# A change to a kernel

A Trainium2 kernel in raw Bass. Each change is traced through the code before it is run; then its result is given, and at the end why.

## The inputs

From the reference program:

~~~python
kernel_name = 'mk_conv_preact_d2_conv_nchw512_r4_75d9f8'
~~~

The reference program's inputs, by name, type and shape:

~~~text
x: float32 [32, 128, 28, 28]
L0_conv_weight: float32 [128, 128, 3, 3]
L0_conv_bias: float32 [128]
L0_conv_mask_weight: float32 [128]
L0_conv_filter: float32 [128, 1]
L1_conv_ln_w: float32 [128]
L1_conv_ln_b: float32 [128]
L1_conv_q_w: float32 [128, 128]
L1_conv_k_w: float32 [128, 128]
L1_conv_v_w: float32 [128, 128]
L1_conv_o_w: float32 [128, 128]
L1_conv_W1: float32 [8, 16, 16]
L1_conv_b1: float32 [8, 1, 16]
L1_conv_ttt_ln_w: float32 [8, 16]
L1_conv_ttt_ln_b: float32 [8, 16]
L1_conv_lr_w: float32 [8, 1, 128]
L1_conv_lr_b: float32 [8, 1, 1]
L1_conv_tok_idx_delta: float32 [16]
L1_conv_post_w: float32 [128]
L1_conv_post_b: float32 [128]
~~~

## The kernel

This version passes the check below. Parts that the changes do not touch are left out, as marked.

~~~python
from contextlib import ExitStack
import numpy as np
import concourse.bass as bass
from concourse import mybir
ALU = mybir.AluOpType
ACT = mybir.ActivationFunctionType
AX = mybir.AxisListType
F32 = mybir.dt.float32
F16 = mybir.dt.float16
B, C, H, W = 32, 128, 28, 28
HW = H * W
PH, PW = H + 2, W + 2
GN_CH = 4
NH, HD, CS = 8, 16, 16
GB = 8
NG = B // GB
NCH = HW // CS
NSLOT = NCH * NG
TURN = 2
ROWS = 14
HALF = ROWS * W
# ... lines 22 to 25 left out
PROJ = 3 * C + NH
V_BIAS, V_MW, V_FILT, V_LNW, V_LNB, V_PW, V_PB = range(7)
NVEC = 7
R_G, R_B, R_LRB, R_DELTA = 0, C, 2 * C, 2 * C + NH
NROW = 2 * C + NH + CS
class Steps:
    def __init__(self, sem, names):
        self.sem, self.names = sem, names.split()
    def count(self, name, slot, back=0):
        k = len(self.names)
        if isinstance(slot, tuple):
            reg, mul, add = slot
            return reg * (mul * k) + ((add - back) * k + self.names.index(name) + 1)
        return (slot - back) * k + self.names.index(name) + 1
class Step:
    def __init__(self, sem):
        self.sem = sem
    def count(self, slot, back=0):
        if isinstance(slot, tuple):
# ... lines 45 to 50 stand in the diff
    return (slot[0], slot[1], slot[2] + d) if isinstance(slot, tuple) else slot + d
def phase(slot, m):
    return (slot[2] if isinstance(slot, tuple) else slot) % m
def exists(slot, n):
    return isinstance(slot, tuple) or 0 <= slot < n
def program(nc, x, convw, vecs, wqkvl, wo, rows, w1b1, gmat, ramp, ident, causal, blk, invtok, rope, out):
    ctx = ExitStack()
    with ctx:
        def sb(name, shape, dt=F32):
            return ctx.enter_context(nc.sbuf_tensor(name, shape, dt))
        def sem(name):
            return ctx.enter_context(nc.semaphore(name))
        def steps(name, names):
            return Steps(sem(name), names)
        def step(name):
            return Step(sem(name + "_done"))
        xres = sb("xres", [C, B, HW])
# ... lines 68 to 74 left out
        ident16 = sb("ident16", [128, 128], F16)
        blk_s = sb("blk_s", [128, 128])
        blk16 = sb("blk16", [128, 128], F16)
        causal_s = sb("causal_s", [128, CS])
        invtok_s = sb("invtok_s", [128, CS])
        rope_s = sb("rope_s", [128, 2, NCH, HD])
# ... lines 81 to 83 left out
        mv1 = sb("mv1", [C, 2, 2])
        mean_off = sb("mean_off", [C, B])
        cmb = sb("cmb", [C, B])
        gstd = sb("gstd", [C, B])
        gscale = sb("gscale", [C, B])
        gshift = sb("gshift", [C, B])
# ... lines 90 to 97 stand in the diff
        pad = (qt[:, :, :, :, :, :].rearrange("p a b c d e -> p (a b c d e)")[:, 0:4 * PH * PW]
               .rearrange("c (a k i j) -> c a k i j", a=2, k=2, j=PW))
        rc = sb("rc", [C, 2, H])
        rcw = sb("rcw", [C, 2, H])
        cen = sb("cen", [C, 8])
        ab = sb("ab", [C, 2, 2, H])
        wb = sb("wb", [128, NG, 2 * C])
        wb16 = sb("wb16", [128, NG, 2, 2 * C], F16)
        wmean = sb("wmean", [128, 2 * NH])
        tok = sb("tok", [128, CS])
        cmask = sb("cmask", [128, CS])
        fold = sb("fold", [128, CS])
        fold16 = sb("fold16", [128, CS], F16)
        nlnb = sb("nlnb", [128, C])
        ones = sb("ones", [1, 128])
        nlrb = sb("nlrb", [128, NH])
        g2 = sb("g2", [128, C])
        econst = sb("econst", [128, NH])
# ... lines 116 to 118 left out
        lst = sb("lst", [128, 2, 6])
        lmv = sb("lmv", [128, 2, 5])
        rope_a = sb("rope_a", [128, 2, 2 * C])
        rope_b = sb("rope_b", [128, 2, 2 * C])
        qk = sb("qk", [128, 4, 2 * C])
        u = sb("u", [128, 4, C])
# ... lines 125 to 133 stand in the diff
        m16 = sb("m16", [128, 2, 2, NH, 128], F16)
        xm = (m16[:, :, :, :, :].rearrange("p a b c d -> p (a b c d)").bitcast(F32)[:, 0:2 * HW]
              .rearrange("p (a n) -> p a n", a=2))
        zsq = sb("zsq", [128, C])
        zs = sb("zs", [128, 5, NH])
        xh = sb("xh", [128, C])
        xg = sb("xg", [128, C])
        gp = sb("gp", [128, 2, C])
        m12 = sb("m12", [128, 2, NH])
# ... lines 143 to 145 left out
        gr16 = sb("gr16", [128, 2, C], F16)
        osq = sb("osq", [128, C])
        osm = sb("osm", [128, 3, NH])
# ... lines 149 to 159 left out
        p_proj, p_norm, p_kt, p_qt, p_m = bank("p_proj"), bank("p_norm"), bank("p_kt", F16), bank("p_qt", F16), bank("p_m")
        p_z = [bank("p_z0"), bank("p_z1")]
        p_out = bank("p_out")
        p_conv = [[p_proj, p_norm], [p_m, p_z[0]]]
        p_gn = p_z[1]
        s_x = sem("x_loaded")
        s_first = [sem(f"x_pair_{k}_loaded") for k in range(GB // 2)]
        s_small = sem("tables_loaded")
        s_convw = sem("conv_weights_loaded")
# ... lines 169 to 174 stand in the diff
        gn_p = steps("group_norm_means", "mean var")
        gn_s = steps("group_norm_root", "root")
        cv_g = steps("image_normalised", "gx bias")
        cv_s = steps("conv_scalar", "relu high")
        cv_v = steps("conv_mask_vector", "rows cols weigh moment total floor inv ratio magic round dist absd row_part col_part masked")
        cv_p = steps("conv_pool", "mask lo")
# ... lines 181 to 193 left out
        ln_affine_done = step("ln_affine")
        project_done = step("project")
        rope_cos_done = step("rope_cos")
        rope_sin_lo_done = step("rope_sin_lo")
        rope_sin_hi_done = step("rope_sin_hi")
        rate_logit_done = step("rate_logit")
# ... lines 200 to 207 stand in the diff
        target_done = step("target")
        qk_high_done = step("qk_high")
        k_transposed_done = [step("k_transposed_0"), step("k_transposed_1")]
        q_transposed_done = [step("q_transposed_0"), step("q_transposed_1")]
        q_compact_done = step("q_compact")
        k_dot_q_done = step("k_dot_q")
# ... lines 214 to 222 left out
        state_grad_done = step("state_grad")
# ... lines 224 to 254 left out
        o_add_done = step("o_add")
# ... lines 256 to 264 left out
        def img(b):
            return b[0] * b[1] + b[2] if isinstance(b, tuple) else b
        def group_of(b):
            return (b[0], 1, 0) if isinstance(b, tuple) else b // GB
        def first_of_next(b):
            return b[0] * GB + GB if isinstance(b, tuple) else (b // GB + 1) * GB
        def next_group_image(b, k):
            return (b[0], GB, GB + k) if isinstance(b, tuple) else (b // GB + 1) * GB + k
        def one(n):
            return bass.ds(n, 1)
        def image_of(b):
            return xres[:, one(img(b)), :].rearrange("c o n -> c (o n)")
        s_apart = {}
        def apart(eng):
            if str(eng.engine) not in s_apart:
                s_apart[str(eng.engine)] = sem(f"waits_carried_{len(s_apart)}")
            eng.sem_inc(s_apart[str(eng.engine)], 1)
        def heads(ap):
            return ap.rearrange("p (h d) -> p h d", d=HD)
# ... lines 284 to 289 stand in the diff
            g = phase(slot, NG)
            if isinstance(slot, tuple):
                start = slot[0] * (TURN * CS) + (slot[2] // NG) * CS
            else:
                start = (slot // NG) * CS
            return xres[:, g * GB:(g + 1) * GB, bass.ds(start, CS)]
        LEAD, LAST = 4, 3
        def guard(step):
            return lambda s, *h: step(s, *h) if exists(s, NSLOT) else None
        def over_slots(eng, body):
            for s in range(-LEAD, TURN * NG):
                body(s)
            with eng.Fori(1, (NCH - 1) // TURN) as n:
                for g in range(TURN * NG):
                    body((n, TURN * NG, g))
            for s in range(NG * (NCH - 1), NSLOT + LAST):
                body(s)
        def over_images(eng, body):
            for b in range(GB):
                body(b, False)
            with eng.Fori(1, NG - 1) as q:
                for i in range(GB):
                    body((q, GB, i), False)
            for b in range(GB * (NG - 1), B):
                body(b, True)
        @block.sync
        def _(sp):
            for dst, src in ((vec, vecs), (gmat_s, gmat), (ramp_s, ramp)):
                sp.dma_start(dst[:, :], src).then_inc(s_small, 16)
            for k in range(GB // 2):
                sp.dma_start(xres[:, 2 * k:2 * k + 2, :], x[2 * k:2 * k + 2].rearrange("b c n -> c b n")).then_inc(s_first[k], 16)
            sp.dma_start(convw_s[:, :, :], convw.rearrange("c (t o) -> c t o", t=9)).then_inc(s_convw, 16)
            sp.wait_ge(s_small, FIRST_TABLES)
            for dst, src in ((row[:, :], rows), (wo_s[:, :], wo), (wqkvl_s[:, :], wqkvl), (ident_s[:, :], ident),
                             (blk_s[:, :], blk), (causal_s[:, :], causal), (invtok_s[:, :], invtok),
                             (rope_s[:, :, :, :], rope.rearrange("p (a n d) -> p a n d", a=2, d=HD)),
                             (w1b1_s[:, :, :], w1b1.rearrange("p (a c) -> p a c", a=2))):
                sp.dma_start(dst, src).then_inc(s_small, 16)
            for q in range(1, NG):
                if q > 1:
# ... lines 330 to 341 stand in the diff
            pool.memset(pad[:, :, :, :, :], 0.0).then_inc(s_pad, 1)
            pool.memset(eps_s[:, 0:1], 1e-5).then_inc(s_pad, 1)
            pool.memset(eps_s[:, 1:2], 1e-6).then_inc(s_pad, 1)
            pool.memset(eps_s[:, 2:3], 1e-6 * STATE_SCALE * STATE_SCALE).then_inc(s_pad, 1)
            pool.memset(econst[:, :], float(np.e)).then_inc(s_pad, 1)
            pool.memset(ones[:, :], 1.0).then_inc(s_pad, 1)
            def mask_sum(b):
                pool.wait_ge(cv_v.sem, cv_v.count("col_part", b))
                a = ab[:, phase(b, 2), 0, :].rearrange("p (i o) -> p i o", o=1).to_broadcast([C, H, W])
                c = ab[:, phase(b, 2), 1, :].rearrange("p (o j) -> p o j", o=1).to_broadcast([C, H, W])
                pool.tensor_tensor(mk[:, :].rearrange("p (i j) -> p i j", j=W), a, c, ALU.add).then_inc(cv_p.sem, 1)
            def relu_low(b):
                p = phase(b, 2)
# ... lines 355 to 360 stand in the diff
            def image(b, last):
                if exists(later(b, 2), B):
                    mask_sum(later(b, 2))
                    relu_low(later(b, 2))
            over_images(pool, image)
            @guard
# ... lines 367 to 373 left out
            def w_low(s):
                g = phase(s, 4)
                pool.wait_ge(w_high_done.sem, w_high_done.count(s))
                pool.tensor_tensor(wb16[:, g, 1, :], wb[:, g, :], wb16[:, g, 0, :], ALU.subtract).then_inc(w_low_done.sem, 1)
            @guard
            def q_bias(s):
# ... lines 380 to 382 left out
                pool.tensor_tensor(oqb[:, :], qk[:, phase(s, 4), 0:C], row[:, R_B:R_B + C], ALU.add).then_inc(q_bias_done.sem, 1)
# ... lines 384 to 388 left out
            def g_hat(s):
                pool.wait_ge(g_scaled_done.sem, g_scaled_done.count(s))
                pool.wait_ge(target_done.sem, target_done.count(s))
                pool.tensor_tensor(gp[:, 0, :], xg[:, :], u[:, phase(s, 4), :], ALU.add).then_inc(g_hat_done.sem, 1)
# ... lines 393 to 397 left out
            def g_both(s):
                pool.wait_ge(g_centre_done.sem, g_centre_done.count(s))
                pool.wait_ge(g_along_done.sem, g_along_done.count(s))
                pool.tensor_tensor(ge[:, 1, :], ge[:, 0, :], xm2[:, :], ALU.subtract).then_inc(g_both_done.sem, 1)
# ... lines 402 to 406 left out
            def o_sum_q(s):
# ... lines 408 to 410 left out
                pool.tensor_tensor(oo[:, :], ozg[:, :], oqb[:, :], ALU.add).then_inc(o_sum_q_done.sem, 1)
            @guard
            def rope_sum(s):
                pool.wait_ge(rope_sin_hi_done.sem, rope_sin_hi_done.count(s))
                if reaches(s, 4):
                    pool.wait_ge(q_bias_done.sem, q_bias_done.count(s, 4))
                if reaches(s, 4):
                    pool.wait_ge(qk_high_done.sem, qk_high_done.count(s, 4))
                pool.tensor_tensor(qk[:, phase(s, 4), :], rope_a[:, phase(s, 2), :], rope_b[:, phase(s, 2), :],
                                   ALU.add).then_inc(rope_sum_done.sem, 1)
            @guard
# ... lines 422 to 430 stand in the diff
                pool.tensor_tensor(lrt[:, phase(s, 2), 1, :], econst[:, :], lrt[:, phase(s, 2), 0, :],
                                   ALU.pow).then_inc(rate_exp_done.sem, 1)
            @guard
            def m_low(s):
                pool.wait_ge(m_high_done.sem, m_high_done.count(s))
                pool.wait_ge(m_mask_done.sem, m_mask_done.count(s))
                pool.tensor_tensor(mc16[:, phase(s, 2), 1, :], m32[:, :], mc16[:, phase(s, 2), 0, :],
                                   ALU.subtract).then_inc(m_low_done.sem, 1)
            @guard
            def xs_scale(s):
                g, p = phase(s, NG), phase(s, 2)
                dst = xs[:, p, :].rearrange("p (b t) -> p b t", t=CS)
                if not isinstance(s, tuple) and s == 0:
                    pool.wait_ge(gn_v.sem, gn_v.count("shift", NG))
# ... lines 445 to 447 left out
                pool.tensor_tensor(dst, chunk(s), gscale[:, g * GB:(g + 1) * GB].rearrange(
                    "p (b o) -> p b o", o=1).to_broadcast([C, GB, CS]), ALU.mult).then_inc(xs_scale_done.sem, 1)
            @guard
            def xs_shift(s):
                g, p = phase(s, NG), phase(s, 2)
                dst = xs[:, p, :].rearrange("p (b t) -> p b t", t=CS)
                pool.wait_ge(xs_scale_done.sem, xs_scale_done.count(s))
                pool.tensor_tensor(dst, dst, gshift[:, g * GB:(g + 1) * GB].rearrange(
                    "p (b o) -> p b o", o=1).to_broadcast([C, GB, CS]), ALU.add).then_inc(xs_shift_done.sem, 1)
            def slot(s):
# ... lines 458 to 472 left out
            over_slots(pool, slot)
        @block.scalar
        def _(act):
# ... lines 476 to 493 left out
            def relu(b):
# ... lines 495 to 499 left out
                act.activation(pad[:, phase(b, 2), 0, 1:H + 1, 1:W + 1],
                               xm[:, phase(b, 2), :].rearrange("p (i j) -> p i j", j=W), ACT.Copy).then_inc(cv_s.sem, 1)
            gn_root(0, 0, GB)
# ... lines 503 to 510 left out
            act.activation(convw16[:, 0, :, :], convw_s[:, :, :], ACT.Copy, scale=CONV_SCALE).then_inc(cw.sem, 1)
            relu(0)
            relu(1)
            def image(b, last):
                i = phase(b, GB)
# ... lines 516 to 518 left out
                    normalise(later(b, 3))
                    add_bias(later(b, 3))
                if i == 4 and not last:
                    gn_root(later(group_of(b), 1), first_of_next(b), GB)
                if exists(later(b, 2), B):
                    relu(later(b, 2))
# ... lines 525 to 530 stand in the diff
                act.wait_ge(w_step_done.sem, w_step_done.count(s))
                if reaches(s, 1):
                    act.wait_ge(o_sum_done.sem, o_sum_done.count(s, 1))
                act.activation(osq[:, :], p_z[phase(s, 2)][:, C:2 * C], ACT.Square).then_inc(o_square_done.sem, 1)
            @guard
            def z_square(s):
# ... lines 537 to 539 left out
            def o_root(s):
                act.wait_ge(o_sum_done.sem, o_sum_done.count(s))
                act.activation(osm[:, 1, :], osm[:, 0, :], ACT.Sqrt, bias=eps_s[:, 2:3], scale=1.0 / HD).then_inc(o_root_done.sem, 1)
            @guard
            def z_root(s):
                act.wait_ge(z_sum_done.sem, z_sum_done.count(s))
                act.activation(zs[:, 1, :], zs[:, 0, :], ACT.Sqrt, bias=eps_s[:, 2:3], scale=1.0 / HD).then_inc(z_root_done.sem, 1)
            @guard
            def w_high(s):
                act.wait_ge(w_step_done.sem, w_step_done.count(s))
                act.activation(wb16[:, phase(s, 4), 0, :], wb[:, phase(s, 4), :], ACT.Copy).then_inc(w_high_done.sem, 1)
            @guard
            def kt_copy(s, h):
# ... lines 553 to 555 left out
                act.activation(kt[:, phase(s, 2), h, :, :, :].rearrange("p a b c -> p (a b c)"), p_kt[:, :],
                               ACT.Copy).then_inc(kt_copy_done[h].sem, 1)
            @guard
            def qt_copy(s, h):
                act.wait_ge(q_transposed_done[h].sem, q_transposed_done[h].count(s))
                if reaches(s, 2):
                    act.wait_ge(state_out_done.sem, state_out_done.count(s, 2))
                act.activation(qt[:, phase(s, 2), h, :, :, :].rearrange("p a b c -> p (a b c)"), p_qt[:, :],
                               ACT.Copy).then_inc(qt_copy_done[h].sem, 1)
            @guard
# ... lines 566 to 574 stand in the diff
                if reaches(s, 2):
                    act.wait_ge(k_dot_q_done.sem, k_dot_q_done.count(s, 2))
                act.activation(qc[:, phase(s, 2), :, :, :].rearrange("p a h t -> p (a h t)"), p_m[:, C:3 * C],
                               ACT.Copy).then_inc(qc_copy_done.sem, 1)
            @guard
            def post_affine(s):
# ... lines 581 to 589 left out
            def g_high(s):
                act.wait_ge(g_rated_done.sem, g_rated_done.count(s))
                if reaches(s, 1):
                    act.wait_ge(state_grad_done.sem, state_grad_done.count(s, 1))
                act.activation(gr16[:, 0, :], gr[:, :], ACT.Copy).then_inc(g_high_done.sem, 1)
# ... lines 595 to 614 left out
            def m_high(s):
# ... lines 616 to 620 left out
                act.activation(mc16[:, phase(s, 2), 0, :], m32[:, :], ACT.Copy).then_inc(m_high_done.sem, 1)
            @guard
            def m_blocks_rest(s):
                act.wait_ge(m_low_done.sem, m_low_done.count(s))
                act.wait_ge(m_high_done.sem, m_high_done.count(s))
                if reaches(s, 2):
                    act.wait_ge(state_grad_done.sem, state_grad_done.count(s, 2))
                for b in range(M_SPLIT, GB):
                    last = act.activation(
                        m16[:, phase(s, 2), :, :, :].rearrange("p a h (b d) -> p (a h) b d", d=CS)[:, :, b, :],
                        mc16[:, phase(s, 2), :, :].rearrange("p a (h d) -> p (a h) d", d=CS), ACT.Copy,
                        scale=blk_s[:, b * CS:b * CS + 1])
# ... lines 633 to 640 left out
            def slot(s):
# ... lines 642 to 650 left out
                ln_root(later(s, 3))
                w_high(later(s, -3))
                post_norm(later(s, -3))
                g_high(later(s, -1))
                ln_norm(later(s, 3))
                z_square(s)
# ... lines 657 to 662 stand in the diff
        @block.vector
        def _(dve):
            def stats_half(b, h):
                if reaches(b, 1):
                    dve.wait_ge(bn1.sem, bn1.count("aggr", b, 1))
                apart(dve)
# ... lines 669 to 678 left out
            def gn_centre(i, first, n):
                cols = bass.ds(first, n)
                dve.wait_ge(gn_p.sem, gn_p.count("mean", i))
                dve.tensor_tensor(mean_off[:, cols], stat(first, n, 0), p_gn[:, 0:n], ALU.subtract).then_inc(gn_v.sem, 1)
                dve.wait_ge(gn_v.sem, gn_v.count("off", i))
                dve.tensor_tensor(cmb[:, cols], mean_off[:, cols], mean_off[:, cols], ALU.mult).then_inc(gn_v.sem, 1)
                dve.wait_ge(gn_v.sem, gn_v.count("sq", i))
                dve.tensor_tensor(cmb[:, cols], cmb[:, cols], stat(first, n, 1), ALU.add).then_inc(gn_v.sem, 1)
            def gn_scale(i, first, n):
                cols = bass.ds(first, n)
                dve.wait_ge(gn_s.sem, gn_s.count("root", i))
                apart(dve)
                dve.reciprocal(gscale[:, cols], gstd[:, cols]).then_inc(gn_v.sem, 1)
                dve.wait_ge(gn_v.sem, gn_v.count("scale", i))
                dve.scalar_tensor_tensor(out=gshift[:, cols], in0=p_gn[:, 0:n], scalar=-1.0, in1=gscale[:, cols],
# ... lines 694 to 697 left out
            def mask_sums(b):
# ... lines 699 to 702 left out
                dve.tensor_reduce(rc[:, 0, :], img2, AX.X, ALU.add).then_inc(cv_v.sem, 1)
                dve.tensor_reduce(rc[:, 1, :], img2.rearrange("c i j -> c j i"), AX.X, ALU.add).then_inc(cv_v.sem, 1)
            @when_image
            def mask_weigh(b):
                dve.wait_ge(cv_v.sem, cv_v.count("cols", b))
# ... lines 708 to 710 left out
            def mask_moment(b):
                dve.wait_ge(cv_v.sem, cv_v.count("weigh", b))
                dve.tensor_reduce(cen[:, 0:2], rcw[:, :, :], AX.X, ALU.add).then_inc(cv_v.sem, 1)
                dve.tensor_reduce(cen[:, 2:3], rc[:, 0, :], AX.X, ALU.add).then_inc(cv_v.sem, 1)
# ... lines 715 to 727 left out
            def mask_magic(b):
                dve.wait_ge(cv_v.sem, cv_v.count("ratio", b))
                dve.tensor_scalar(cen[:, 0:2], cen[:, 5:7], float(H), ROUND, ALU.min, ALU.add).then_inc(cv_v.sem, 1)
            @when_image
            def mask_round(b):
                dve.wait_ge(cv_v.sem, cv_v.count("magic", b))
                dve.tensor_scalar(cen[:, 5:7], cen[:, 0:2], ROUND, None, ALU.subtract).then_inc(cv_v.sem, 1)
            @when_image
            def mask_dist(b):
# ... lines 737 to 739 left out
                dve.tensor_tensor(ab[:, phase(b, 2), :, :], ramp_s[:, :].rearrange("c (a i) -> c a i", a=2),
                                  cen[:, 5:7].rearrange("c (a o) -> c a o", o=1).to_broadcast([C, 2, H]),
                                  ALU.subtract).then_inc(cv_v.sem, 1)
# ... lines 743 to 749 left out
            def mask_parts(b):
                p = phase(b, 2)
                dve.wait_ge(cv_v.sem, cv_v.count("absd", b))
                dve.tensor_scalar(ab[:, p, 0, :], ab[:, p, 0, :], mwn[:, 0:1], 1.0, ALU.mult, ALU.add).then_inc(cv_v.sem, 1)
# ... lines 754 to 762 left out
            def add_conv(b, h):
                dve.wait_ge(cv_t.sem, cv_t.count(f"half{h}", b))
                part = image_of(b)[:, h * HALF:(h + 1) * HALF]
                dve.scalar_tensor_tensor(out=part, in0=p_conv[phase(b, 2)][h][:, 0:HALF],
                                         scalar=1.0 / CONV_SCALE, in1=part,
                                         op0=ALU.mult, op1=ALU.add).then_inc(ev_v.sem, 1)
# ... lines 769 to 789 left out
            for b in range(GB):
# ... lines 791 to 796 left out
            gn_centre(0, 0, GB)
            gn_scale(0, 0, GB)
# ... lines 799 to 812 left out
            dve.scalar_tensor_tensor(out=convw16[:, 1, :, :], in0=convw_s[:, :, :], scalar=CONV_SCALE,
                                     in1=convw16[:, 0, :, :], op0=ALU.mult, op1=ALU.subtract).then_inc(cw.sem, 1)
# ... lines 815 to 820 left out
            prepared(dve.tensor_copy(ident16[:, :], ident_s[:, :]))
            prepared(dve.tensor_copy(blk16[:, :], blk_s[:, :]))
            prepared(dve.tensor_tensor(tok[:, :], invtok_s[:, :], row[:, R_DELTA:R_DELTA + CS], ALU.add))
            prepared(dve.tensor_scalar(tok[:, :], tok[:, :], 0.0, None, ALU.max))
            prepared(dve.tensor_tensor(cmask[:, :], causal_s[:, :], tok[:, :], ALU.mult))
            prepared(dve.tensor_reduce(fold[:, :], ident_s[:, :].rearrange("p (b t) -> p t b", t=CS), AX.X, ALU.add))
            prepared(dve.tensor_copy(fold16[:, :], fold[:, :]))
            prepared(dve.tensor_scalar(nlnb[:, :], row[:, R_B:R_B + C], -1.0, None, ALU.mult))
            prepared(dve.tensor_scalar(nlrb[:, :], row[:, R_LRB:R_LRB + NH], -1.0, None, ALU.mult))
            prepared(dve.tensor_tensor(g2[:, :], row[:, R_G:R_G + C], row[:, R_G:R_G + C], ALU.mult))
            w1f = w1b1_s[:, :, :].rearrange("p a c -> p (a c)")
            prepared(dve.tensor_reduce(wmean[:, :], heads(w1f), AX.X, ALU.add))
            prepared(dve.tensor_scalar(wmean[:, :], wmean[:, :], 1.0 / HD, None, ALU.mult))
            prepared(dve.tensor_tensor(heads(w1f), heads(w1f), over_dims(wmean[:, :]), ALU.subtract))
            for g in range(NG):
                prepared(dve.tensor_scalar(wb[:, g, :], w1f, STATE_SCALE, None, ALU.mult))
            prepared(dve.tensor_copy(wb16[:, :, 0, :], wb[:, :, :]))
            prepared(dve.tensor_tensor(wb16[:, :, 1, :], wb[:, :, :], wb16[:, :, 0, :], ALU.subtract))
            assert done[0] == N_PREP
            def image(b, last):
                i = phase(b, GB)
# ... lines 842 to 845 left out
                if ahead and i == 0:
                    dve.wait_ge(s_x, b[0] * 16 + 16 if isinstance(b, tuple) else (b // GB + 1) * 16)
# ... lines 848 to 874 left out
                if turn:
                    gn_centre(later(group_of(b), 1), first_of_next(b), GB)
# ... lines 877 to 883 left out
                if turn:
                    gn_scale(later(group_of(b), 1), first_of_next(b), GB)
            over_images(dve, image)
            sum_half(B - 1, 0)
            sum_half(B - 1, 1)
            sum_image(B - 1)
# ... lines 890 to 895 stand in the diff
                                         part.rearrange("p a (h o d) -> p (a h) o d", o=1, d=HD)
                                         .to_broadcast([128, 2 * NH, n, HD]),
# ... lines 898 to 920 stand in the diff
                dve.tensor_reduce(osm[:, 0, :], heads(osq[:, :]), AX.X, ALU.add).then_inc(o_sum_done.sem, 1)
            @guard
            def z_sum(s):
                dve.wait_ge(z_square_done.sem, z_square_done.count(s))
                dve.tensor_reduce(zs[:, 0, :], heads(zsq[:, :]), AX.X, ALU.add).then_inc(z_sum_done.sem, 1)
            @guard
# ... lines 927 to 930 left out
            def o_hat(s):
                dve.wait_ge(o_inverse_done.sem, o_inverse_done.count(s))
                dve.tensor_tensor(heads(ozh[:, :]), heads(p_z[phase(s, 2)][:, C:2 * C]), over_dims(osm[:, 2, :]),
# ... lines 934 to 939 left out
            def z_hat(s):
                dve.wait_ge(z_inverse_done.sem, z_inverse_done.count(s))
                dve.tensor_tensor(heads(xh[:, :]), heads(p_z[phase(s, 2)][:, 0:C]), over_dims(zs[:, 2, :]),
# ... lines 943 to 949 left out
            def rope_cos(s):
                p = phase(s, 2)
                n = one(chunk_no(s))
                a16 = p_proj[:, 0:2 * C].rearrange("p (h d) -> p h d", d=HD)
                cos = rope_s[:, 0, n, :].to_broadcast([128, 2 * NH, HD])
# ... lines 955 to 957 left out
                dve.tensor_tensor(heads(rope_a[:, p, :]), a16, cos, ALU.mult).then_inc(rope_cos_done.sem, 1)
            @guard
            def rope_sin_lo(s):
                p = phase(s, 2)
                n = one(chunk_no(s))
                a16 = p_proj[:, 0:2 * C].rearrange("p (h d) -> p h d", d=HD)
                dve.wait_ge(project_done.sem, project_done.count(s))
                lo, other = 0, 8
                dve.tensor_tensor(heads(rope_b[:, p, :])[:, :, lo:lo + 8], a16[:, :, other:other + 8],
                                  rope_s[:, 1, n, lo:lo + 8].to_broadcast([128, 2 * NH, 8]),
                                  ALU.mult).then_inc(rope_sin_lo_done.sem, 1)
            @guard
            def rope_sin_hi(s):
                p = phase(s, 2)
                n = one(chunk_no(s))
                a16 = p_proj[:, 0:2 * C].rearrange("p (h d) -> p h d", d=HD)
                lo, other = 8, 0
                dve.tensor_tensor(heads(rope_b[:, p, :])[:, :, lo:lo + 8], a16[:, :, other:other + 8],
                                  rope_s[:, 1, n, lo:lo + 8].to_broadcast([128, 2 * NH, 8]),
                                  ALU.mult).then_inc(rope_sin_hi_done.sem, 1)
            @guard
            def rate_logit(s):
# ... lines 980 to 982 left out
                dve.tensor_tensor(lrt[:, p, 0, :], nlrb[:, :], p_proj[:, 3 * C:PROJ], ALU.subtract).then_inc(rate_logit_done.sem, 1)
            @guard
            def g_means(s):
                dve.wait_ge(g_dot_done.sem, g_dot_done.count(s))
                dve.tensor_reduce(m12[:, 0:2, :].rearrange("p a h -> p (a h)"),
                                  heads(gp[:, :, :].rearrange("p a c -> p (a c)")), AX.X, ALU.add).then_inc(g_means_done.sem, 1)
# ... lines 989 to 1001 left out
            def g_along(s):
                dve.wait_ge(g_means_done.sem, g_means_done.count(s))
                dve.scalar_tensor_tensor(out=heads(xm2[:, :]), in0=heads(xh[:, :]), scalar=1.0 / HD,
                                         in1=over_dims(m12[:, 1, :]), op0=ALU.mult, op1=ALU.mult).then_inc(g_along_done.sem, 1)
            @guard
            def g_centre(s):
                dve.wait_ge(g_means_done.sem, g_means_done.count(s))
                dve.scalar_tensor_tensor(out=heads(ge[:, 0, :]), in0=over_dims(m12[:, 0, :]), scalar=-1.0 / HD,
                                         in1=heads(gp[:, 0, :]), op0=ALU.mult, op1=ALU.add).then_inc(g_centre_done.sem, 1)
            @guard
            def g_rated(s):
                dve.wait_ge(g_both_done.sem, g_both_done.count(s))
                dve.wait_ge(z_rate_done.sem, z_rate_done.count(s))
                dve.tensor_tensor(heads(gr[:, :]), heads(ge[:, 1, :]), over_dims(zs[:, 3, :]), ALU.mult).then_inc(g_rated_done.sem, 1)
            @guard
            def k_minus_v(s):
# ... lines 1018 to 1020 left out
                dve.tensor_tensor(ut[:, phase(s, 2), :], qk[:, phase(s, 4), C:2 * C], p_proj[:, 2 * C:3 * C],
                                  ALU.subtract).then_inc(k_minus_v_done.sem, 1)
# ... lines 1023 to 1033 left out
            def g_low(s):
                dve.wait_ge(g_high_done.sem, g_high_done.count(s))
                dve.wait_ge(g_rated_done.sem, g_rated_done.count(s))
                dve.tensor_tensor(gr16[:, 1, :], gr[:, :], gr16[:, 0, :], ALU.subtract).then_inc(g_low_done.sem, 1)
# ... lines 1038 to 1049 left out
            def m_mask(s):
# ... lines 1051 to 1053 left out
                dve.scalar_tensor_tensor(out=m32[:, :].rearrange("p (a c) -> p a c", c=CS),
                                         in0=p_m[:, 0:C].rearrange("p (a c) -> p a c", c=CS), scalar=1.0,
                                         in1=cmask[:, :].rearrange("p (o c) -> p o c", o=1).to_broadcast([128, NH, CS]),
                                         op0=ALU.add, op1=ALU.mult).then_inc(m_mask_done.sem, 1)
            @guard
            def rate_sum(s):
                p = phase(s, 2)
                dve.wait_ge(rate_exp_done.sem, rate_exp_done.count(s))
                dve.tensor_scalar(lrt[:, p, 2, :], lrt[:, p, 1, :], 1.0, -HD / STATE_SCALE ** 2, ALU.add,
# ... lines 1063 to 1078 left out
            def o_add(s):
                dve.wait_ge(out_project_done.sem, out_project_done.count(s))
                dve.tensor_tensor(chunk(s), p_out[:, 128:256].rearrange("p (b t) -> p b t", t=CS), chunk(s),
                                  ALU.add).then_inc(o_add_done.sem, 1)
            @guard
            def m_blocks(s):
                dve.wait_ge(m_low_done.sem, m_low_done.count(s))
                dve.wait_ge(m_high_done.sem, m_high_done.count(s))
                if reaches(s, 2):
                    dve.wait_ge(state_grad_done.sem, state_grad_done.count(s, 2))
                spread(m16[:, phase(s, 2), :, :, :], mc16[:, phase(s, 2), :, :], M_SPLIT).then_inc(m_blocks_done.sem, 1)
            def slot(s):
# ... lines 1091 to 1102 left out
                post_inverse(later(s, -2))
                o_add(later(s, -3))
                post_offset(later(s, -2))
                ln_inverse(later(s, 4))
                g_rated(s)
                ln_offset(later(s, 4))
# ... lines 1109 to 1115 stand in the diff
                z_hat(later(s, 1))
# ... lines 1117 to 1123 stand in the diff
            over_slots(dve, slot)
        @block.tensor
        def _(pe):
            def gn_mean(i, first, n):
                pe.matmul(p_gn[:, 0:n], gmat_s[:, :], mv[:, bass.ds(first, n), 0:1].rearrange("c n o -> c (n o)"),
                          start=True, stop=True).then_inc(gn_p.sem, 1)
# ... lines 1130 to 1134 left out
            def conv(b, h):
# ... lines 1136 to 1140 left out
                for t in range(9):
                    r, c = h * ROWS + t // 3, t % 3
                    for j, (w, a) in enumerate(HL):
                        mm = pe.matmul(p_conv[p][h][:, 0:HALF].rearrange("o (i j) -> o i j", j=W), convw16[:, w, t, :],
                                       pad[:, p, a, r:r + ROWS, c:c + W], start=(t == 0 and j == 0), stop=(t == 8 and j == 2))
                mm.then_inc(cv_t.sem, 1)
            pe.wait_ge(s_small, FIRST_TABLES)
            pe.wait_ge(bn1.sem, bn1.count("aggr", GB - 1))
            gn_mean(0, 0, GB)
            gn_var(0, 0, GB)
            pe.wait_ge(cw.sem, cw.count("low", 0))
            pe.wait_ge(s_pad, 6)
            def image(b, last):
                turn = phase(b, GB) == 4 and not last
                conv(b, 0)
                if turn:
                    pe.wait_ge(bn1.sem, bn1.count("aggr", next_group_image(b, GB - 1)))
                    gn_mean(later(group_of(b), 1), first_of_next(b), GB)
                conv(b, 1)
                if turn:
                    gn_var(later(group_of(b), 1), first_of_next(b), GB)
            over_images(pe, image)
            pe.wait_ge(ev_v.sem, ev_v.count("aggr", B - 1))
            gn_mean(NG, 0, B)
            gn_var(NG, 0, B)
            pe.wait_ge(s_prep, N_PREP)
            @guard
            def state_grad(s):
                p = phase(s, 2)
                z = p_z[p]
                pe.wait_ge(g_low_done.sem, g_low_done.count(s))
                pe.wait_ge(m_blocks_done.sem, m_blocks_done.count(s))
                pe.wait_ge(m_blocks_rest_done.sem, m_blocks_rest_done.count(s))
                for base, op, g in ((C, None, 0), (2 * C, kb, 0)):
# ... lines 1175 to 1181 stand in the diff
                    mm = pe.matmul(z[:, 3 * C:4 * C], blk16[:, :], gr16[:, c, :], start=False, stop=(c == 1),
                                   skip_group_check=True)
                mm.then_inc(state_grad_done.sem, 1)
            @guard
            def state_out(s):
                pe.wait_ge(qt_copy_done[1].sem, qt_copy_done[1].count(s))
# ... lines 1188 to 1193 left out
                for a in range(2):
                    bias = wb16[:, g, a, C:2 * C].rearrange("p (o c) -> p o c", o=1).to_broadcast([128, 2, C])
                    pe.matmul(z[:, 0:2 * C].rearrange("p (o c) -> p o c", o=2), ident16[:, :], bias,
                              start=(a == 0), stop=False, skip_group_check=True)
                for base, op in ((0, kt), (C, qt)):
                    for h in range(NH):
                        cols = slice(base + h * HD, base + (h + 1) * HD)
                        for j, (a, c) in enumerate(HL):
                            mm = pe.matmul(z[:, cols], op[:, p, h // 4, a, h % 4, :], wb16[:, g, c, h * HD:(h + 1) * HD],
                                           start=False, stop=(j == 2), skip_group_check=True)
                mm.then_inc(state_out_done.sem, 1)
# ... lines 1205 to 1214 left out
                          skip_group_check=True).then_inc(project_done.sem, 1)
            @guard
            def to_tokens(s):
                pe.wait_ge(xs_shift_done.sem, xs_shift_done.count(s))
                if reaches(s, 1):
                    pe.wait_ge(ln_affine_done.sem, ln_affine_done.count(s, 1))
# ... lines 1221 to 1243 stand in the diff
                pe.wait_ge(post_norm_done.sem, post_norm_done.count(s))
                if reaches(s, 1):
                    pe.wait_ge(o_add_done.sem, o_add_done.count(s, 1))
# ... lines 1247 to 1259 stand in the diff
                pe.wait_ge(post_affine_done.sem, post_affine_done.count(s))
                pe.matmul(p_out[:, 128:256], wo_s[:, :], onT[:, :], start=True, stop=True).then_inc(out_project_done.sem, 1)
            @guard
            def k_dot_q(s):
                p = phase(s, 2)
                pe.wait_ge(qc_copy_done.sem, qc_copy_done.count(s))
                pe.wait_ge(kt_copy_done[0].sem, kt_copy_done[0].count(s))
                pe.wait_ge(kt_copy_done[1].sem, kt_copy_done[1].count(s))
                for h in range(NH):
                    for j, (a, c) in enumerate(HL):
                        mm = pe.matmul(p_m[:, h * CS:(h + 1) * CS], kt[:, p, h // 4, a, h % 4, :], qc[:, p, c, h, :],
                                       start=(j == 0), stop=(j == 2))
                mm.then_inc(k_dot_q_done.sem, 1)
# ... lines 1273 to 1276 left out
            def slot(s):
# ... lines 1278 to 1290 left out
            over_slots(pe, slot)
def _tables():
# ... lines 1293 to 1297 left out
    blk = (p[:, None] // CS == p[None, :] // CS).astype(f)
    causal = (p[:, None] % CS <= np.arange(CS)[None, :]).astype(f)
    invtok = np.tile(f(1) / np.arange(1, CS + 1, dtype=f), (128, 1))
    inv = (f(1) / f(10000.0) ** (np.arange(0, HD, 2, dtype=f) / f(HD))).astype(f)
    pos = (np.arange(NCH)[None, :] * CS + (p % CS)[:, None]).astype(f)
# ... lines 1303 to 1306 left out
def kernel(**inputs):
# ... lines 1308 to 1312 left out
    arrays = {
# ... lines 1314 to 1317 left out
        "wqkvl": np.concatenate([a[L1 + "q_w"], a[L1 + "k_w"], a[L1 + "v_w"], a[L1 + "lr_w"].reshape(NH, C)], 0).T,
        "wo": a[L1 + "o_w"].T,
        "rows": np.concatenate([everywhere(a[L1 + n]) for n in ("ttt_ln_w", "ttt_ln_b", "lr_b", "tok_idx_delta")], 1),
        "w1b1": np.concatenate([np.tile(a[L1 + "W1"].transpose(1, 0, 2).reshape(HD, C), (GB, 1)),
# ... lines 1322 to 1325 left out
    order = ["x", "convw", "vecs", "wqkvl", "wo", "rows", "w1b1", "gmat", "ramp", "ident", "causal", "blk", "invtok", "rope"]
# ... lines 1327 to 1335 left out
~~~

## The check

Each version is built for the chip and then run in the instruction-level simulator with its race detector on. The run must end, and the outputs must be finite and agree with the reference within bounds. A version can fail by a data race, a semaphore race, a deadlock, NaN or inf, wrong values, a read of memory that it has not written, or a refusal by the build. The simulator fills memory that was never written with NaN and refuses most reads of bytes that still belong to an earlier tile.

## Change 1, to the kernel above

~~~diff
--- before.py
+++ after.py
@@ -45,6 +45,17 @@
             reg, mul, add = slot
             return reg * mul + (add - back + 1)
         return slot - back + 1
+class Arrive:
+    def __init__(self, sems, each):
+        self.sems, self.each = sems, each
+    def sem_of(self, slot):
+        return self.sems[phase(slot, len(self.sems))]
+    def count(self, slot, back=0):
+        n = len(self.sems)
+        if isinstance(slot, tuple):
+            reg, mul, add = slot
+            return reg * (mul // n * self.each) + ((add - back) // n + 1) * self.each
+        return ((slot - back) // n + 1) * self.each
 def reaches(slot, back):
     return isinstance(slot, tuple) or slot - back >= 0
 def later(slot, d):
@@ -90,8 +101,8 @@
         mwn = sb("mwn", [C, 1])
         convw_s = sb("convw_s", [C, 9, C])
         convw16 = sb("convw16", [C, 2, 9, C], F16)
-        kb = sb("kb", [128, 4, 2, NH, 128], F16)
-        early = kb[:, :, :, :, :].rearrange("p a b c d -> p (a b c d)").bitcast(F32)
+        kb = sb("kb", [128, 4, NH, GB, 2, HD], F16)
+        early = kb[:, :, :, :, :, :].rearrange("p a b c d e -> p (a b c d e)").bitcast(F32)
         gx = early[:, 0:4 * HW].rearrange("p (a n) -> p a n", a=4)
         mk = early[:, 4 * HW:5 * HW]
         qt = sb("qt", [128, 2, 2, 2, 4, 128], F16)
@@ -125,9 +136,9 @@
         ut = sb("ut", [128, 2, C])
         lrt = sb("lrt", [128, 2, 4, NH])
         lr = sb("lr", [128, 4, NH])
-        hl16 = sb("hl16", [128, 2, 2, 2, C], F16)
+        hl16 = sb("hl16", [128, 2, 2, NH, 2, HD], F16)
         kt = sb("kt", [128, 2, 2, 2, 4, 128], F16)
-        qb = sb("qb", [128, 2, 2, NH, 128], F16)
+        qb = sb("qb", [128, 2, NH, GB, 2, HD], F16)
         m32 = sb("m32", [128, C])
         mc16 = sb("mc16", [128, 2, 2, C], F16)
         qc = sb("qc", [128, 2, 2, NH, CS], F16)
@@ -169,6 +180,7 @@
         s_out = sem("out_stored")
         s_prep = sem("tables_prepared")
         s_mwn = sem("mask_weight_prepared")
+        s_zero = sem("blocks_zeroed")
         s_pad = sem("pad_zeroed")
         bn1 = steps("image_stats", "half0 half1 image aggr")
         gn_v = steps("group_norm_vector", "off sq var scale shift")
@@ -200,8 +212,8 @@
         k_minus_v_done = step("k_minus_v")
         rate_sum_done = step("rate_sum")
         rate_done = step("rate")
-        k_blocks_done = step("k_blocks")
-        q_blocks_done = step("q_blocks")
+        k_blocks_done = Arrive([sem(f"k_blocks_{n}_landed") for n in range(4)], 16 * GB)
+        q_blocks_done = Arrive([sem(f"q_blocks_{n}_landed") for n in range(2)], 16 * GB)
         rope_sum_done = step("rope_sum")
         qk_low_done = step("qk_low")
         rate_exp_done = step("rate_exp")
@@ -284,6 +296,10 @@
         def over_dims(ap):
             n = ap.shape[1]
             return ap.rearrange("p (h o) -> p h o", o=1).to_broadcast([128, n, HD])
+        def split(slot, a):
+            return hl16[:, phase(slot, 2), :, :, a, :].rearrange("p k h d -> p (k h) d")
+        def block_of(buf, n, h, a):
+            return buf[:, n, h, :, a, :]
         def chunk_no(slot):
             return slot[0] * TURN + slot[2] // NG if isinstance(slot, tuple) else slot // NG
         def chunk(slot):
@@ -330,12 +346,26 @@
                     sp.wait_ge(s_x, 16 * (q - 1))
                 sp.dma_start(xres[:, q * GB:(q + 1) * GB, :],
                              x[q * GB:(q + 1) * GB].rearrange("b c n -> c b n")).then_inc(s_x, 16)
-            ends = list(range(8, NCH - 1, 8)) + [NCH - 3, NCH - 1, NCH]
-            ends = sorted(set(ends))
-            for k, end in enumerate(ends):
-                sp.wait_ge(o_add_done.sem, o_add_done.count(NG * end - 1))
-                cols = slice((ends[k - 1] if k else 0) * CS, end * CS)
-                sp.dma_start(out[:, :, cols].rearrange("b c n -> c b n"), xres[:, :, cols]).then_inc(s_out, 16)
+            ends = sorted(set(list(range(8, NCH - 1, 8)) + [NCH - 3, NCH - 1, NCH]))
+            at = {NG * end + LAST: (start, end) for start, end in zip([0] + ends, ends)}
+            sp.wait_ge(s_zero, 2)
+            def k_blocks(s):
+                sp.wait_ge(qk_low_done.sem, qk_low_done.count(s))
+                sp.wait_ge(qk_high_done.sem, qk_high_done.count(s))
+                if reaches(s, 4):
+                    sp.wait_ge(state_grad_done.sem, state_grad_done.count(s, 4))
+                for b in range(GB):
+                    rows = slice(b * CS, (b + 1) * CS)
+                    sp.dma_start(kb[rows, phase(s, 4), :, b, :, :], hl16[rows, phase(s, 2), 1, :, :, :]).then_inc(
+                        k_blocks_done.sem_of(s), 16)
+            for s in range(NSLOT + 2 * LAST):
+                if s < NSLOT:
+                    k_blocks(s)
+                if s in at:
+                    start, end = at[s]
+                    sp.wait_ge(o_add_done.sem, o_add_done.count(NG * end - 1))
+                    cols = slice(start * CS, end * CS)
+                    sp.dma_start(out[:, :, cols].rearrange("b c n -> c b n"), xres[:, :, cols]).then_inc(s_out, 16)
             sp.wait_ge(s_out, 16 * len(ends))
         @block.gpsimd
         def _(pool):
@@ -355,6 +385,7 @@
                 pool.wait_ge(cv_s.sem, cv_s.count("high", b))
                 pool.tensor_tensor(pad[:, p, 1, 1:H + 1, 1:W + 1], xm[:, p, :].rearrange("p (i j) -> p i j", j=W),
                                    pad[:, p, 0, 1:H + 1, 1:W + 1], ALU.subtract).then_inc(cv_p.sem, 1)
+            pool.memset(qb[:, :, :, :, :, :], 0.0).then_inc(s_zero, 1)
             for b in range(2):
                 mask_sum(b)
                 relu_low(b)
@@ -422,9 +453,7 @@
             def qk_low(s):
                 pool.wait_ge(qk_high_done.sem, qk_high_done.count(s))
                 pool.wait_ge(rope_sum_done.sem, rope_sum_done.count(s))
-                pool.tensor_tensor(hl16[:, phase(s, 2), :, 1, :],
-                                   qk[:, phase(s, 4), :].rearrange("p (a c) -> p a c", a=2),
-                                   hl16[:, phase(s, 2), :, 0, :], ALU.subtract).then_inc(qk_low_done.sem, 1)
+                pool.tensor_tensor(split(s, 1), heads(qk[:, phase(s, 4), :]), split(s, 0), ALU.subtract).then_inc(qk_low_done.sem, 1)
             @guard
             def rate_exp(s):
                 pool.wait_ge(rate_logit_done.sem, rate_logit_done.count(s))
@@ -525,6 +554,7 @@
             over_images(act, image)
             gn_root(NG, 0, B)
             act.wait_ge(s_prep, N_PREP)
+            act.wait_ge(s_zero, 2)
             @guard
             def o_square(s):
                 act.wait_ge(state_grad_done.sem, state_grad_done.count(s))
@@ -566,9 +596,20 @@
             def qk_high(s):
                 act.wait_ge(rope_sum_done.sem, rope_sum_done.count(s))
                 if reaches(s, 2):
-                    act.wait_ge(q_blocks_done.sem, q_blocks_done.count(s, 2))
-                act.activation(hl16[:, phase(s, 2), :, 0, :],
-                               qk[:, phase(s, 4), :].rearrange("p (a c) -> p a c", a=2), ACT.Copy).then_inc(qk_high_done.sem, 1)
+                    act.wait_ge(q_blocks_done.sem_of(later(s, -2)), q_blocks_done.count(s, 2))
+                    act.wait_ge(k_blocks_done.sem_of(later(s, -2)), k_blocks_done.count(s, 2))
+                act.activation(split(s, 0), heads(qk[:, phase(s, 4), :]), ACT.Copy).then_inc(qk_high_done.sem, 1)
+            @guard
+            def q_blocks(s):
+                act.wait_ge(qk_low_done.sem, qk_low_done.count(s))
+                act.wait_ge(qk_high_done.sem, qk_high_done.count(s))
+                if reaches(s, 2):
+                    act.wait_ge(q_transposed_done[1].sem, q_transposed_done[1].count(s, 2))
+                    act.wait_ge(q_compact_done.sem, q_compact_done.count(s, 2))
+                for b in range(GB):
+                    rows = slice(b * CS, (b + 1) * CS)
+                    act.dma_start(qb[rows, phase(s, 2), :, b, :, :], hl16[rows, phase(s, 2), 0, :, :, :]).then_inc(
+                        q_blocks_done.sem_of(s), 16)
             @guard
             def qc_copy(s):
                 act.wait_ge(q_compact_done.sem, q_compact_done.count(s))
@@ -657,6 +698,7 @@
                 kt_copy(later(s, 1), 0)
                 z_root(s)
                 m_high(s)
+                q_blocks(later(s, 2))
                 post_affine(later(s, -3))
                 ln_affine(later(s, 3))
             over_slots(act, slot)
@@ -890,6 +932,7 @@
             sum_kept(B - 1)
             dve.wait_ge(ev_v.sem, ev_v.count("aggr", B - 1))
             gn_centre(NG, 0, B)
+            dve.memset(early, 0.0).then_inc(s_zero, 1)
             gn_scale(NG, 0, B)
             def spread(dst, part, n=GB):
                 return dve.tensor_tensor(dst.rearrange("p a h (b d) -> p (a h) b d", d=HD)[:, :, 0:n, :],
@@ -898,23 +941,11 @@
                                          blk16[:, 0:n * HD].rearrange("p (o b d) -> p o b d", o=1, d=HD)
                                          .to_broadcast([128, 2 * NH, n, HD]), ALU.mult)
             @guard
-            def k_blocks(s):
-                dve.wait_ge(qk_low_done.sem, qk_low_done.count(s))
-                dve.wait_ge(qk_high_done.sem, qk_high_done.count(s))
-                if reaches(s, 4):
-                    dve.wait_ge(state_grad_done.sem, state_grad_done.count(s, 4))
-                spread(kb[:, phase(s, 4), :, :, :], hl16[:, phase(s, 2), 1, :, :]).then_inc(k_blocks_done.sem, 1)
-            @guard
             def w_step(s):
                 g = phase(s, 4)
                 dve.wait_ge(state_grad_done.sem, state_grad_done.count(s))
                 dve.scalar_tensor_tensor(out=wb[:, g, :], in0=p_z[phase(s, 2)][:, 2 * C:4 * C], scalar=tok[:, CS - 1:CS],
                                          in1=wb[:, g, :], op0=ALU.mult, op1=ALU.add).then_inc(w_step_done.sem, 1)
-            @guard
-            def q_blocks(s):
-                if reaches(s, 2):
-                    dve.wait_ge(q_transposed_done[1].sem, q_transposed_done[1].count(s, 2))
-                spread(qb[:, phase(s, 2), :, :, :], hl16[:, phase(s, 2), 0, :, :]).then_inc(q_blocks_done.sem, 1)
             @guard
             def o_sum(s):
                 dve.wait_ge(o_square_done.sem, o_square_done.count(s))
@@ -1109,7 +1140,6 @@
                 m_blocks(s)
                 g_low(s)
                 z_sum(later(s, 1))
-                k_blocks(later(s, 3))
                 z_inverse(later(s, 1))
                 post_stats(later(s, -1))
                 rate_logit(later(s, 3))
@@ -1117,7 +1147,6 @@
                 rate_sum(later(s, 2))
                 rate(later(s, 1))
                 w_step(s)
-                q_blocks(later(s, 3))
                 o_sum(s)
                 rope_sin_lo(later(s, 4))
                 rope_cos(later(s, 4))
@@ -1175,7 +1204,7 @@
                     for h in range(NH):
                         cols = slice(base + h * HD, base + (h + 1) * HD)
                         for j, (a, c) in enumerate(HL):
-                            lhs = m16[:, p, a, h, :] if op is None else kb[:, phase(s, 4), a, h, :]
+                            lhs = m16[:, p, a, h, :] if op is None else block_of(kb, phase(s, 4), h, a)
                             pe.matmul(z[:, cols], lhs, gr16[:, c, h * HD:(h + 1) * HD],
                                       start=False, stop=(j == 2), skip_group_check=True)
                 for c in range(2):
@@ -1221,23 +1250,23 @@
                 pe.transpose(p_norm[:, 0:C], xs[:, phase(s, 2), :], ident_s[:, :]).then_inc(to_tokens_done.sem, 1)
             @guard
             def k_transposed(s, h):
-                pe.wait_ge(k_blocks_done.sem, k_blocks_done.count(s))
+                pe.wait_ge(k_blocks_done.sem_of(s), k_blocks_done.count(s))
                 if reaches(s, 1 - h):
                     pe.wait_ge(kt_copy_done[1 - h].sem, kt_copy_done[1 - h].count(s, 1 - h))
                 for a in range(2):
                     for i in range(4):
                         c = (a * 4 + i) * 128
-                        mm = pe.transpose(p_kt[:, c:c + 128], kb[:, phase(s, 4), a, 4 * h + i, :], ident16[:, :])
+                        mm = pe.transpose(p_kt[:, c:c + 128], block_of(kb, phase(s, 4), 4 * h + i, a), ident16[:, :])
                 mm.then_inc(k_transposed_done[h].sem, 1)
             @guard
             def q_transposed(s, h):
-                pe.wait_ge(q_blocks_done.sem, q_blocks_done.count(s))
+                pe.wait_ge(q_blocks_done.sem_of(s), q_blocks_done.count(s))
                 if reaches(s, 1 - h):
                     pe.wait_ge(qt_copy_done[1 - h].sem, qt_copy_done[1 - h].count(s, 1 - h))
                 for a in range(2):
                     for i in range(4):
                         c = (a * 4 + i) * 128
-                        mm = pe.transpose(p_qt[:, c:c + 128], qb[:, phase(s, 2), a, 4 * h + i, :], ident16[:, :])
+                        mm = pe.transpose(p_qt[:, c:c + 128], block_of(qb, phase(s, 2), 4 * h + i, a), ident16[:, :])
                 mm.then_inc(q_transposed_done[h].sem, 1)
             @guard
             def post_to_channels(s):
@@ -1247,13 +1276,13 @@
                 pe.transpose(p_out[:, 0:128], on[:, :], ident_s[:, :]).then_inc(post_to_channels_done.sem, 1)
             @guard
             def q_compact(s):
-                pe.wait_ge(q_blocks_done.sem, q_blocks_done.count(s))
+                pe.wait_ge(q_blocks_done.sem_of(s), q_blocks_done.count(s))
                 if reaches(s, 1):
                     pe.wait_ge(m_mask_done.sem, m_mask_done.count(s, 1))
                 for a in range(2):
                     for h in range(NH):
                         c = C + (a * NH + h) * CS
-                        mm = pe.matmul(p_m[:, c:c + CS], qb[:, phase(s, 2), a, h, :], fold16[:, :], start=True, stop=True)
+                        mm = pe.matmul(p_m[:, c:c + CS], block_of(qb, phase(s, 2), h, a), fold16[:, :], start=True, stop=True)
                 mm.then_inc(q_compact_done.sem, 1)
             @guard
             def out_project(s):
~~~

### Trace

1. Hunks in order.
 - `Arrive`: one semaphore per buffer slot, `each` = 16*8 = 128.
 - `kb` becomes [128,4,NH,GB,2,HD]; `early` is recast from it.
 - `hl16` becomes [128,2,kind,NH,2,HD]; `qb` becomes [128,2,NH,GB,2,HD].
 - `s_zero` is new; `k_blocks_done` has 4 semaphores, `q_blocks_done` has 2.
 - `split` and `block_of` are view helpers.
 - SP issues `k_blocks` DMAs, with the output stores interleaved.
 - Pool clears `qb`; `qk_low` uses the new views.
 - ACT waits on `s_zero`; `qk_high` gets new waits; `q_blocks` becomes eight ACT DMAs, called at `later(s, 2)`.
 - DVE clears `early`; its `k_blocks` and `q_blocks` are removed.
 - PE waits and stationary operands are rewritten.

2. Space. `kb` old: 4*2*8*128 = 8192 fp16. New: 4*8*8*2*16 = 8192. `qb` old: 2*2*8*128 = 4096; new: 2*8*8*2*16 = 4096. `hl16` stays at 1024. `early` is 4096 fp32 and its users take 5*784 = 3920. No growth.

3. Values. `split(s, a)` takes `hl16[:, p, :, :, a, :]`: kind stride 256, head stride 32, and 8*32 = 256, so `(k h)` merges into 16 rows of 16. `heads(qk)` is also [128,16,16], q heads first. Kind 1 is k and kind 0 is q, as before. For b = 3 the DMA copies partitions 48..63, all heads, 32 elements per head, into `kb[48:64, n, h, 3, :, :]`. `block_of(kb, n, h, a)` reads b stride 32, d stride 1, thus columns b*16+d. Row group b is nonzero only in its own 16 columns. That is what the `blk16` product gave, so the values agree.

4. DMA legality. Source and destination are both fp16, so there is no cast. The partition range comes from dim 0 only, 16 partitions. The later dims stay inside the row. Runs are 64 bytes, which is slow but legal. SP and ACT are the two HWDGE issuers.

5. Off-diagonal bytes. Who writes them first? `dve.memset(early, 0.0)` covers all 4096 words of `kb`, and the Pool `memset` covers all of `qb`. Each increments `s_zero` by 1; SP and ACT wait for 2, which needs both. PE reads only after the DMA semaphores, whose DMAs were issued after that wait. Later DMAs overwrite the diagonal blocks only. Closed by `sp.wait_ge(s_zero, 2)` and `act.wait_ge(s_zero, 2)`.

6. Is `early` still in use when cleared? `gx` and `mk` feed the masked image, then `relu`, `relu_low`, and conv. DVE reaches the memset after `ev_v` "aggr" of B-1, which follows `add_conv` of every image, each after `cv_t`. Conv 31 needs `pad` of image 31, made from `xm`. All of that use lies before the memset. SP's `k_blocks(0)` waits for the memset, and no printed input load needs SP beyond that wait, so no cycle arises.

7. `Arrive.count`. Integer slot 9 with n=4: (9//4+1)*128 = 384, the third use of semaphore 1. Loop slot (r,8,5) with r=1 is slot 13: 1*(8//4*128) + (5//4+1)*128 = 512, and integer 13 gives (3+1)*128 = 512. With back=2 and add=0: (-2)//4 = -1, so 256r+0; r=1 is slot 6, 6//4+1 = 2, 256. Equal. The semaphore is phase(-2,4) = 2 and 6%4 = 2. For q: n=2, r=1, add=0, back=2 gives 512+0; slot 6 gives (3+1)*128 = 512. The largest q count is 98*128 = 12544.

8. Can increments of different uses meet one wait? The Trainium skill's DMA page warns that two in-flight DMAs sharing a semaphore can fill each other's counts. Eight share one here, but the wait asks for all 128. The next use of k semaphore s%4 is slot s+4, issued after `state_grad_done(s)`, and PE runs `state_grad(s)` behind `k_transposed(s)`. ACT's own wait for k slot s is in `qk_high(s+2)`, and SP's slot s+4 waits for `qk_high_done(s+4)`, later on ACT. For q, slot s+2 is issued by ACT after `qk_high(s+2)`, `q_transposed_done[1](s)` and `q_compact_done(s)`, so every waiter of slot s has passed. Closed.

9. `hl16` reuse. `qk_high(s)` overwrites phase s%2 after both DMA sets of s-2 have landed. `qk_low(s)` waits for `qk_high_done(s)` and inherits that order. The DMAs wait for both high and low. Step 8's waits also protect the destinations: `kb` from `state_grad(s-4)`, `qb` from both of its readers.

10. Removed DVE waits. `k_blocks(s+3)` taught DVE that `qk_low(s+3)` and hence `rope_sum(s+3)` were done. Does an access lean on it? `rope_sin_lo(s+4)` writes `rope_b[:, p, :]` with only `project_done(s+4)`, while Pool's `rope_sum(s+2)` reads that phase. `k_minus_v(s+3)` reads both `qk` of s+3 and `p_proj`, so it must follow `rope_sum(s+3)`, and `project(s+4)` must follow it because `p_proj` is one bank. That chain rests on data dependences whose wait lines (1018-1020 and 1205-1213) are left out. If they are as those reads require, `project_done(s+4)` carries `rope_sum(s+3)`, beyond the s+2 needed. `rope_cos(s+4)` follows `rope_sin_lo` on DVE and inherits it. No printed line shows an exposed race.

11. Other DVE users of the removed waits. `w_step` waits for `state_grad(s)`; `o_sum` for `o_square`; `g_low` for `g_high(s)`, which carries `state_grad(s-1)`. `rate_sum` waits for `rate_exp`. None needed the removed ones. On Pool, `rope_sum(s)` overwriting `qk` still has `qk_high(s-4)`, and `k_minus_v(s-4)` through `rope_sin_hi`.

12. Can SP's stores stall the pipeline? For end=8 the key is 4*8+3 = 35. SP issues `k_blocks(35)`, then waits for `o_add(31)`, which DVE runs in turn 34. ACT's `qk_high(37)` needs `k_blocks(35)`: issued. `kt_copy(later(s, 1), 0)` at turn 34 also uses slot 35. Slot 36 is needed from turn 35 on. The margin is exactly enough. In the middle, end=24: key 99, wait `o_add(95)`, turn 98, slots up to 99 issued. At the end, keys 187, 195 and 199 lie inside `range(202)`, so every store is issued.

13. Does ACT's `q_blocks(s+2)` block ACT? It waits for slot s transposes and compaction and for `qk_low(s+2)`. `qk_high(s+2)` ran earlier on ACT, and `qk_high(s+3)` needs `q_blocks(s+1)`, also issued earlier. The first call that acts is turn -2, slot 0. A cycle would need PE to want q slot s+2 before `m_high(s)`'s inputs; the PE `slot` body is left out, so this is not decided by printed lines. The k side uses offset 1 in ACT, which suggests the same for q.

14. PE operands. The stationary view is now [128,8,16], 128 columns in two free dims, partition step one row. The element step is 1 within each run and it starts on a 2-byte multiple. The Trainium skill places the partition in dim 0 only and allows later element steps. It does not say whether a two-dim stationary pattern is refused. The fp16 transposes still write contiguous 128-column outputs, whole 4-byte words.

15. Weighing. Values, counts, zeroing and buffer reuse all close. What remains is possible only: a pruned wait in left-out lines, the PE order against `q_blocks(s+2)`, and acceptance of the two-dim stationary view. The riskiest new access is the DMA overwrite of `hl16`-fed blocks against PE reads, closed by the `state_grad_done`, `q_transposed_done[1]` and `q_compact_done` waits. The forecast is a pass.

Verdict before the run: it passes the check (chance of passing: 77 in 100).

### Result

The version was refused by the build.

~~~text
AssertionError: matmul: the stationary operand (lhsT) lowers to [[8192, 128], [32, 8], [1, 16]], which must be a [K, M] pattern with exactly one free dimension (got 3 dims including the partition dim); slice or rearrange lhsT so its free dims merge (the compiler back end: "RHS AP can only have one free dimension")
  line 317, in over_slots: body(s)
  line 1311, in slot: k_transposed(later(s, 2), 0)
  line 314, in <lambda>: return lambda s, *h: step(s, *h) if exists(s, NSLOT) else None
  line 1259, in k_transposed: mm = pe.transpose(p_kt[:, c:c + 128], block_of(kb, phase(s, 4), 4 * h + i, a), ident16[:, :])
~~~

## Trying a fix

Step 14 saw the two free dims of the stationary view but left their legality open. The build refuses them: in `[[8192, 128], [32, 8], [1, 16]]`, 8192 is one `kb` row, 32 the step from block b to b+1, and 16 is `HD`. The change put the half index of size 2 inside `GB`, so each b steps 2*16 = 32 while its run covers 16, and the pair cannot merge. `k_transposed` is only the first user; `q_transposed`, `q_compact` and the `kb` branch of `state_grad` take the same shape. With a d step of 1, the stored b step must be 16. Putting the half index outside `GB` in both buffers supplies that for all four through `block_of`, and the two DMA destinations follow. Changing `block_of` alone could not merge the old strides.

~~~diff
--- before.py
+++ after.py
@@ -102,5 +102,5 @@
         convw_s = sb("convw_s", [C, 9, C])
         convw16 = sb("convw16", [C, 2, 9, C], F16)
-        kb = sb("kb", [128, 4, NH, GB, 2, HD], F16)
+        kb = sb("kb", [128, 4, NH, 2, GB, HD], F16)
         early = kb[:, :, :, :, :, :].rearrange("p a b c d e -> p (a b c d e)").bitcast(F32)
         gx = early[:, 0:4 * HW].rearrange("p (a n) -> p a n", a=4)
@@ -139,5 +139,5 @@
         hl16 = sb("hl16", [128, 2, 2, NH, 2, HD], F16)
         kt = sb("kt", [128, 2, 2, 2, 4, 128], F16)
-        qb = sb("qb", [128, 2, NH, GB, 2, HD], F16)
+        qb = sb("qb", [128, 2, NH, 2, GB, HD], F16)
         m32 = sb("m32", [128, C])
         mc16 = sb("mc16", [128, 2, 2, C], F16)
@@ -300,5 +300,5 @@
             return hl16[:, phase(slot, 2), :, :, a, :].rearrange("p k h d -> p (k h) d")
         def block_of(buf, n, h, a):
-            return buf[:, n, h, :, a, :]
+            return buf[:, n, h, a, :, :].rearrange("p b d -> p (b d)")
         def chunk_no(slot):
             return slot[0] * TURN + slot[2] // NG if isinstance(slot, tuple) else slot // NG
@@ -357,5 +357,5 @@
                 for b in range(GB):
                     rows = slice(b * CS, (b + 1) * CS)
-                    sp.dma_start(kb[rows, phase(s, 4), :, b, :, :], hl16[rows, phase(s, 2), 1, :, :, :]).then_inc(
+                    sp.dma_start(kb[rows, phase(s, 4), :, :, b, :], hl16[rows, phase(s, 2), 1, :, :, :]).then_inc(
                         k_blocks_done.sem_of(s), 16)
             for s in range(NSLOT + 2 * LAST):
@@ -609,5 +609,5 @@
                 for b in range(GB):
                     rows = slice(b * CS, (b + 1) * CS)
-                    act.dma_start(qb[rows, phase(s, 2), :, b, :, :], hl16[rows, phase(s, 2), 0, :, :, :]).then_inc(
+                    act.dma_start(qb[rows, phase(s, 2), :, :, b, :], hl16[rows, phase(s, 2), 0, :, :, :]).then_inc(
                         q_blocks_done.sem_of(s), 16)
             @guard
~~~

Each stationary view becomes 128 adjacent fp16 columns, b*16+d, with one free dim. Buffer totals stay 8192 and 4096 elements. Each DMA keeps shape 16 by 8 by 2 by 16 on both sides; the destination's head and half steps, 256 and 128, merge into 16 runs of 32 bytes. Semaphore counts do not move. The main risk is a fault the refusal hid: a wait lost with the removed DVE steps, or the order of `q_blocks` against PE. Chance of passing: 72 in 100.

The patched version deadlocked.

~~~text
DeadlockException: Deadlock detected!
simulate(): machine quiescent with 9 timeline(s) still parked — deadlock:
  Core 0: DVE waits for PE, PE waits for SP, SP waits for DVE.
  The program has branches, so an instruction said to be still to come may never run.
  Core 0: DVE is stuck at I-8171 (EventSemaphore, just before kernel.py:1085): k_dot_q_done (Sem158) is 35 and must be >= 36. PE I-12347 (Matmult, kernel.py:1299) adds 1 on each pass of its loop, and PE is stuck in that loop at I-12734; 10 more instructions would add to it.
  Core 0: PE is stuck at I-12734 (EventSemaphore, just before kernel.py:1259): k_blocks_0_landed (Sem142) is 1152 and must be >= 1280. SP I-473 (DMACopy, kernel.py:359) would add 16, but comes 2 instructions after I-469, where SP is stuck; 319 more instructions would add to it.
[cut]
~~~

### A second try, on top of the first

The first fault is gone: the build accepts the views, and a deadlock it hid now shows. DVE needs `k_dot_q_done` 36, slot 35. PE is parked in `k_transposed` at count 1280 = 10*128 on semaphore 0, slot 36. The SP wait is cut; being for DVE, it is `o_add(31)`, before the store keyed 4*8 + `LAST` = 35, so `k_blocks(36)` follows it. DVE runs `o_add(31)` in turn 34, behind its wait for slot 35. Step 12 gave slot 36 to turn 35, but the first run's trace shows `k_transposed(later(s, 2), 0)`, hence turn 34. The store must be keyed at least one slot later. Whether `k_dot_q(35)` likely sits in PE turn 34 or 35 rests on left-out lines; two slots, key 37, cover both.

~~~diff
--- before.py
+++ after.py
@@ -348,5 +348,5 @@
                              x[q * GB:(q + 1) * GB].rearrange("b c n -> c b n")).then_inc(s_x, 16)
             ends = sorted(set(list(range(8, NCH - 1, 8)) + [NCH - 3, NCH - 1, NCH]))
-            at = {NG * end + LAST: (start, end) for start, end in zip([0] + ends, ends)}
+            at = {NG * end + LAST + 2: (start, end) for start, end in zip([0] + ends, ends)}
             sp.wait_ge(s_zero, 2)
             def k_blocks(s):
~~~

SP now issues `k_blocks(36)` and `k_blocks(37)` before waiting for `o_add(31)`, so PE can pass turns 34 and 35 and DVE can reach that add. Every store shifts alike. The last keys become 189, 197 and 201, still inside `range(202)`, and no `k_blocks` depends on a store, so the delay is harmless. The run already got through some 34 turns without a race report; a fault near the loop's end or in the values remains possible. Chance of passing: 85 in 100.

The patched version passed the check.

The run confirms both patches in the check, though not on a chip. Together they cure the build fault and the deadlock; `LAST + 1` was not run, and `+ 2` allows for a guess at the PE order in left-out lines. The DMA runs shrink from 64 to 32 bytes. No `k_blocks` needs anything that a store writes, but in SP's queue `k_blocks(38)` still stands behind the wait for `o_add(31)`.

## Why change 1 failed

The rule that decides the build fault comes from the message: a stationary operand has exactly one free dimension. Two free dims with counts above 1 merge only when the outer step equals the inner count times the inner step. Before the change this held without effort, because `kb[:, phase(s, 4), a, h, :]` was one contiguous run of 128 elements, and `qb` was sliced in the same way.

The second fault follows from queue order. An engine that blocks in a wait issues nothing behind it, so a store may wait for `o_add` only once SP has issued every block copy that the other engines need to reach that `o_add`. Before the change DVE built the blocks itself, and SP's store loop held nothing that the pipeline needed, so its waits could stall only later stores. Moving `k_blocks` onto SP put pipeline work behind those waits, and the key `NG * end + LAST` left too few slots ahead of them.

On a chip. The build refuses this version, so no program exists and nothing reaches a chip.

The trace in hindsight. Step 14 described the operand correctly, "[128,8,16], 128 columns in two free dims", but left its legality open, and step 15 weighed it as merely possible. The stationary operands printed in the passing kernel have one free dim, `kb[:, phase(s, 4), a, h, :]` among them, which should have marked the new form as the least proven access of the change. Step 15 instead named the block DMAs as the riskiest access.

Step 12 asked the right question and answered it wrongly. It called the margin "exactly enough" and said "Slot 36 is needed from turn 35 on", from the calls of ACT and DVE without those of PE. PE's `slot` body is left out, so that answer was not earned; step 13 treated the same gap as undecided. The first patch kept the margin and deadlocked on it.

Step 10 found no exposed race on `rope_b`, given waits in left-out lines. The patched version changes nothing there and passed with the race detector on. It also leaves `q_blocks(later(s, 2))` in place, which step 13 had left open, and the run ended.

To carry over. When a change re-lays out a buffer that feeds a matmul or transpose as the stationary operand, write out its step and count pairs and check that the free dims merge into one (for counts above 1, outer step = inner count times inner step). When a change moves pipeline work onto a queue that already waits for late results, count the slots ahead of each such wait against every engine that consumes the work.
